# A change to a kernel

A Trainium2 kernel in raw Bass. Each change is traced through the code before it is run; then its result is given, and at the end why.

## The inputs

From the reference program:

~~~python
kernel_name = 'mk_prb_d1_jaxref_r2_8697a6'
~~~

The reference program's inputs, by name, type and shape:

~~~text
L0_attn_x: float32 [4, 1024, 1024]
L0_attn_Wq: float32 [1024, 1024]
L0_attn_bq: float32 [1024]
L0_attn_Wk: float32 [1024, 1024]
L0_attn_bk: float32 [1024]
L0_attn_Wv: float32 [1024, 1024]
L0_attn_bv: float32 [1024]
L0_attn_Wg: float32 [1024, 1024]
L0_attn_bg: float32 [1024]
L0_attn_Wo: float32 [1024, 1024]
L0_attn_bo: float32 [1024]
L0_attn_gn_w: float32 [1024]
L0_attn_gn_b: float32 [1024]
L0_attn_decay: float32 [16]
L0_ffn_weight: float32 [1024, 1024]
L0_ffn_bias: float32 [1024]
L0_ffn_x_tensor_scale: float32 []
~~~

## The kernel

This version passes the check below. Parts that the changes do not touch are left out, as marked.

~~~python
from contextlib import ExitStack
import numpy as np
import concourse.bass as bass
from concourse import mybir
F32 = mybir.dt.float32
F16 = mybir.dt.float16
BF16 = mybir.dt.bfloat16
I32 = mybir.dt.int32
ALU = mybir.AluOpType
ACT = mybir.ActivationFunctionType
AX_X = mybir.AxisListType.X
ds = bass.ds
P = 128
BATCH, SEQ, E = 4, 1024, 1024
HEADS = 16
HD = E // HEADS
PAIRS = HEADS // 2
KT = E // P
HK = KT // 2
GROUP = 512
CH = GROUP // P
GROUPS = BATCH * SEQ // GROUP
VW = HD + 1
SUB = 64
SUBS = GROUP // SUB
BLK = 16
NB = GROUP // BLK
EPS = 1e-5
EXP_BITS = 0x7F800000
F8_MAX, F4_MAX = 448.0, 6.0
RSQRT_SEED = 0x5F3759DF
ROOT_BIAS = float(127 << 22)
# ... lines 33 to 39 stand in the diff
NCONST = sum(n for _, n in CONST_WIDTHS)
START, FIRST, SECOND, MIDDLE, TAIL = range(5)
BODIES = (0, CH, CH, CH * (GROUPS - 2), CH)
PER = {
    "mm0_full": (1, 4, 5, 5, 1), "mm0_free": (1, 4, 5, 5, 1),
    "mm1_full": (1, 4, 5, 6, 1), "mm1_free": (1, 4, 5, 6, 1),
    "t0_full": (0, 5, 5, 5, 1), "t0_free": (1, 5, 5, 5, 1),
    "t1_full": (0, 3, 3, 4, 1), "t1_free": (1, 3, 3, 4, 1),
    "scores_full": (0, 2, 2, 2, 0), "probs_ready": (1, 2, 2, 2, 0),
    "kq_split": (0, 4, 4, 4, 0), "qdec_ready": (0, 2, 2, 2, 0),
    "attn_full": (1, 2, 2, 2, 0), "gstats": (0, 2, 2, 2, 0), "within": (0, 2, 2, 2, 0), "normed": (1, 2, 2, 2, 0),
    "gated": (1, 2, 2, 2, 0), "y_ready": (1, 2, 2, 2, 0),
    "xn_ready": (4, 1, 1, 1, 0), "xq_ready": (1, 1, 1, 1, 0),
# ... lines 53 to 59 stand in the diff
    "w_k": (0, 2, 2, 2, 0), "w_v": (0, 2, 2, 2, 0), "w_q": (0, 2, 2, 2, 0), "w_g": (0, 2, 2, 2, 0),
    "step": (23, 82, 128, 84, 0),
}
DMA = {"xq_moved", "xqf_moved", "f_loaded", "x_moved", "x_loaded", "res_loaded", "out_stored", "late_stored", "w_k", "w_v", "w_q", "w_g"}
PRIMED_PE = ("mm0_full", "mm1_full", "attn_full")
PRIMED_ACT = ("mm0_free", "mm1_free", "t0_free", "t1_free", "normed")
PRIMED_DVE = ("probs_ready", "xq_ready", "f_max", "late_ready")
PRIMED_POOL = ("gated", "y_ready", "xlo_ready")
PRIMED_SP = ("out_stored", "late_stored", "xq_moved", "xqf_moved", "x_moved")
PRIMED = PRIMED_PE + PRIMED_ACT + PRIMED_DVE + PRIMED_POOL + PRIMED_SP
def at(name, phase, body, k):
    unit = 16 if name in DMA else 1
    if phase == START:
        return ((name in PRIMED) + k) * unit
    base = PER[name][START] + sum(PER[name][f] * BODIES[f] for f in range(FIRST, phase))
    return body * (PER[name][phase] * unit) + (base + k) * unit
def bank_uses(phase):
    t0 = ("k0", "u0", "v1", "u1", "g1")
    t1 = ("v0", "k1", "g0")
    return {n: (0, i + 1) for i, n in enumerate(t0)} | {n: (1, i + 1) for i, n in enumerate(t1)}
def mm_use(u, n):
    return 2 * u + 1 + n // 2
def run_phase(eng, phase, body):
# ... lines 83 to 86 left out
    elif phase == FIRST:
        for i in range(CH):
            body(FIRST, i, 0, i, 0)
    else:
        group = {SECOND: 1, TAIL: GROUPS}[phase]
        with eng.Fori(0, BODIES[phase]) as i:
            body(phase, i, group % 2, i, group)
def build(nc, a):
    with ExitStack() as ctx:
        def sb(name, shape, dt=F32):
            return ctx.enter_context(nc.sbuf_tensor(name, shape, dt))
        def bank(name):
            return ctx.enter_context(nc.psum_tensor(name, [P, GROUP], F32))
# ... lines 100 to 114 left out
        maxs = sb("maxs", [P, 53])
# ... lines 116 to 137 left out
        xt = sb("xt", [P, E])
# ... lines 139 to 142 left out
        ftile = sb("ftile", [P, E])
        xqf = sb("xqf", [P, E], BF16)
        res = sb("res", [P, E])
        ls = sb("ls", [P, 20])
        qs = sb("qs", [P, 5, 2 * NB])
        EXTRA, FMAX = SLICES * BATCHES, SLICES * BATCHES + 5
        col = lambda i: cols[:, i:i + 1]
        extra_max = lambda i: alls[:, EXTRA + i:EXTRA + i + 1]
        x_r6, w_ts, w_r6, ffn_scale, out_scale, y_gain, y_least = (col(i) for i in range(7))
        const = {name: consts[:, first:first + n] for name, (first, n) in CONSTS.items()}
        ident, ages, causal, pos, dec_h, dec_c, left, x_ts = (const[name] for name in (
            "ident", "ages", "causal", "pos", "dec_h", "dec_c", "left", "ts"))
        bias = const["bias"].rearrange("p (n r) -> p n r", n=4)
        gnp = const["gnp"].rearrange("p (n r) -> p n r", n=2)
        o_up = o_found[:, 2, :]
        mm = [bank("mm0"), bank("mm1")]
        tp = [bank("tp0"), bank("tp1")]
        banks = {"mm0": mm[0], "mm1": mm[1], "t0": tp[0], "t1": tp[1]}
        four = ctx.enter_context(nc.psum_tensor("four", [P, 4, GROUP], F32))
        sc = [four[:, 0], four[:, 1]]
        ao = [four[:, 2], four[:, 3]]
        s = {name: ctx.enter_context(nc.semaphore(name)) for name in PER}
        const_in = ctx.enter_context(nc.semaphore("const_in"))
        bias_in = ctx.enter_context(nc.semaphore("bias_in"))
        raw_in = [ctx.enter_context(nc.semaphore(f"raw_in{c}")) for c in range(SLICES)]
        stored = [ctx.enter_context(nc.semaphore(f"stored{c}")) for c in range(SLICES)]
        bounded = ctx.enter_context(nc.semaphore("bounded"))
        summed = ctx.enter_context(nc.semaphore("summed"))
        sums_read = ctx.enter_context(nc.semaphore("sums_read"))
# ... lines 172 to 177 stand in the diff
        s["scale_step"] = ctx.enter_context(nc.semaphore("scale_step"))
        hi_done = ctx.enter_context(nc.semaphore("hi_done"))
        lo_done = ctx.enter_context(nc.semaphore("lo_done"))
        masked = ctx.enter_context(nc.semaphore("masked"))
        ages_scaled = ctx.enter_context(nc.semaphore("ages_scaled"))
        tables = ctx.enter_context(nc.semaphore("tables"))
        x_in = [ctx.enter_context(nc.semaphore(f"x_in{j}")) for j in range(CH)]
        bias_sum = ctx.enter_context(nc.semaphore("bias_sum"))
        pe_turn = ctx.enter_context(nc.semaphore("pe_turn"))
        v_ones = ctx.enter_context(nc.semaphore("v_ones"))
        raw = wf[:].rearrange("p a b -> p (a b)").bitcast(F32), yT[:, 1].rearrange("p a b c -> p (a b c)").bitcast(F32)
        raw = [raw[c // 4][:, c % 4 * E:(c % 4 + 1) * E] for c in range(SLICES)]
        def halves(b, c):
            if b == 0 and c < 4:
# ... lines 192 to 197 stand in the diff
        slice_sums = ao[0][:, GROUP - SLICES:GROUP]
        xs = [xt[:], probs[:].rearrange("p a b c -> p (a b c)"), ftile[:], qT[:].rearrange("p a b -> p (a b)")]
        x_banks = [four[:, 2], four[:, 3], four[:, 0], four[:, 1], tp[0], tp[1], mm[0], mm[1]]
        late_res = probs[:].rearrange("p a b c -> p (a b c)")
        def increment(bk, k):
            c = k // 2
            if k % 2 == 0:
                return tp[bk][:, c * VW:(c + 1) * VW]
            first = CH * SUB + c % 2 * VW
            return sc[c // 2][:, first:first + VW]
        block = ctx.enter_context(nc.Block())
        def waiter(eng, phase, body):
            return lambda name, k: eng.wait_ge(s[name], at(name, phase, body, k))
        @block.sync
        def _(sp):
            for name in PRIMED_SP:
                sp.sem_inc(s[name], 16)
            def load_raw(b, c):
                if b:
                    sp.wait_ge(lo_done, SLICES * (b - 1) + c + 1)
                src = a["w_o"][c * P:(c + 1) * P, :] if b == BATCHES - 1 else a["w_" + MATS[c % 4]][2 * b + c // 4]
                sp.dma_start(raw[c], src).then_inc(raw_in[c], 16)
            def store_parts(b, c):
                sp.wait_ge(lo_done, SLICES * b + c + 1)
                for r in (0, PAIRS) if b == 0 and c < 4 else (2 * b + c // 4,):
                    sp.dma_start(a["parts"][c % 4, r].rearrange("p (b x) -> p b x", b=2), halves(b, c))\
                      .then_inc(stored[c], 16)
            def wait_stored(n, r):
                b, u = (0, 0) if r == PAIRS else (r // 2, r % 2)
                sp.wait_ge(stored[4 * u + n], 16 * (b + 1 if u else b + 2))
            sp.dma_start(consts[:], a["consts"]).then_inc(const_in, 16)
            for t in range(CH):
                sp.dma_start(xs[t], a["x"][t * P:(t + 1) * P, :]).then_inc(x_in[t], 16)
            for c in range(SLICES):
                load_raw(0, c)
            for dst, name in ((out_bias[:], "bo"), (res[:], "bf")):
                sp.dma_start(dst, a[name]).then_inc(bias_in, 16)
            def body(phase, i, parity, q, group):
                w = waiter(sp, phase, i)
                rows = ds(group * GROUP - GROUP + q * P, P) if phase != FIRST else None
                def load_x(ahead):
                    first = group * GROUP + GROUP + q * P + ahead * P
                    sp.dma_start(xt[:], a["x"][ds(first, P), :]).then_inc(s["x_loaded"], 16)
# ... lines 241 to 249 stand in the diff
                        sp.dma_start(xnT[:, 1 - parity, j, :, ds(q * P, P)], xhl[:, j, :], transpose=True)\
                          .then_inc(s["x_moved"], 16)
                def move_x():
                    sp.dma_start(xqT[:, 1 - parity, ds(q, 1)].rearrange("p a k t -> p (a k) t"), xq[:],
                                 transpose=True).then_inc(s["xq_moved"], 16)
                def move_f(j):
                    w("xqf_ready", j + 1)
                    sp.dma_start(wf[:, :, ds(q * (2 * P) + j * P, P)], xqf[:], transpose=True)\
                      .then_inc(s["xqf_moved"], 16)
                def load_slice(u, n):
                    w(f"mm{n % 2}_full", mm_use(u, n))
                    if (phase, i, u) == (FIRST, 0, 0):
                        sp.wait_ge(stored[n], 32)
                        sp.wait_ge(lo_done, 4 + n + 1)
                        src, dst = wo[:, :, 4 + n, :], wring[:, n].rearrange("p b k x -> p b (k x)")
                    else:
                        if phase == FIRST:
                            wait_stored(n, q * 2 + u + 1)
                        src = a["parts"][n, ds(q * 2 + u + 1, 1)].rearrange("a p n -> p (a n)")
                        dst = wring[:, n].rearrange("p a b c -> p (a b c)")
                    sp.dma_start(dst, src).then_inc(s["w_" + MATS[n]], 16)
                if phase == TAIL:
                    w("attn_full", 0)
                    w("res_biased", 0)
                    sp.dma_start(late_res, a["x"][rows, :]).then_inc(s["res_loaded"], 16)
                    w("late_stored", 0)
                    sp.wait_ge(s["x_loaded"], at("x_loaded", TAIL, 0, 0))
                    sp.dma_start(xt[:], a["out"][ds(q * P, P), :]).then_inc(s["x_loaded"], 16)
                    w("late_ready", 1)
                    sp.dma_start(a["out"][ds(q * P, P), :], xt[:]).then_inc(s["late_stored"], 16)
                    w("out_ready", 1)
# ... lines 281 to 291 stand in the diff
                                store_parts(i + 1, c)
                            if i + 2 < BATCHES:
                                load_raw(i + 2, c)
                    for n in range(2):
# ... lines 296 to 313 stand in the diff
                    if i == 0:
# ... lines 315 to 330 stand in the diff
                    move_x_parts()
                    load_slice(0, 2)
                    w("xq_ready", 1)
                    load_x(1)
                    load_slice(0, 3)
                    load_slice(1, 0)
                    load_slice(1, 1)
                    move_f(0)
                    load_f(1)
                    load_slice(1, 2)
                    load_slice(1, 3)
                    move_x()
                    w("out_ready", 1)
                    sp.dma_start(a["out"][rows, :], res[:]).then_inc(s["out_stored"], 16)
                    move_f(1)
                    return
                for n in range(4):
                    load_slice(0, n)
                move_x_parts()
                w("xq_ready", 1)
                load_x(1)
                for n in range(4):
                    load_slice(1, n)
                w("out_ready", 1)
                sp.dma_start(a["out"][rows, :], res[:]).then_inc(s["out_stored"], 16)
                move_x()
            sp.wait_ge(s["xT_full"], at("xT_full", START, 0, 2))
            sp.dma_start(xt[:], a["x"][GROUP:GROUP + P, :]).then_inc(s["x_loaded"], 16)
# ... lines 359 to 361 left out
            for phase in (FIRST, SECOND, MIDDLE, TAIL):
                run_phase(sp, phase, body)
            for name in ("out_stored", "late_stored", "w_k", "w_v", "w_q", "w_g"):
                sp.wait_ge(s[name], at(name, TAIL, CH, 0))
            sp.wait_ge(s["x_loaded"], at("x_loaded", TAIL, CH, 0))
        @block.gpsimd
        def _(pool):
# ... lines 369 to 380 left out
            nc.gpsimd.tensor_tensor(out_bias[:], out_bias[:], res[:], ALU.add).then_inc(bias_sum, 1)
            def body(phase, i, parity, q, group):
# ... lines 383 to 402 left out
                def x_lo():
                    w("xhi_ready", 1)
                    nc.gpsimd.tensor_tensor(xhl[:, 1], xt[:], xhl[:, 0], ALU.subtract).then_inc(s["xlo_ready"], 1)
                def add_biases():
# ... lines 407 to 409 left out
                    nc.gpsimd.tensor_tensor(res[:], late_res if phase == TAIL else res[:], out_bias[:],
# ... lines 411 to 424 left out
                if phase == SECOND:
                    add_biases()
                gate_y(1)
            for phase in (FIRST, SECOND, MIDDLE, TAIL):
                run_phase(pool, phase, body)
        @block.scalar
        def _(act):
# ... lines 432 to 444 left out
            def square(b, slices):
                for c in slices:
# ... lines 447 to 451 left out
                    at_slice = SLICES * b + c
                    nc.scalar.activation(halves(b, c)[:, 0].bitcast(BF16), raw[c], ACT.Square,
                                         accum_out=maxs[:, at_slice:at_slice + 1]).then_inc(bounded, 1)
# ... lines 455 to 460 left out
            w = waiter(act, START, 0)
# ... lines 462 to 466 left out
            square(0, range(4, SLICES))
            split_hi(0, range(4, SLICES))
            def body(phase, i, parity, q, group):
# ... lines 470 to 487 left out
                def x_hi():
                    w("x_moved", 0)
                    w("xn_ready", 1)
                    nc.scalar.activation(xhl[:, 0], xt[:], ACT.Copy).then_inc(s["xhi_ready"], 1)
# ... lines 492 to 524 left out
                if phase == FIRST:
# ... lines 526 to 544 left out
            def first_group(evacuate, affine, x_hi, copy_v, decay_k, normalize, i):
                hi = lambda *slices: split_hi(i + 1, slices)
                if i == 1:
                    square(2, range(0, SLICES))
# ... lines 549 to 565 left out
                else:
                    square(1, range(4, SLICES))
# ... lines 568 to 576 left out
                elif i + 2 < BATCHES:
# ... lines 578 to 581 left out
                if 0 < i < BATCHES - 2:
                    square(i + 2, range(4, SLICES))
                normalize(1)
            for phase in (FIRST, SECOND, MIDDLE):
# ... lines 586 to 588 left out
        def _(dve):
            for name in PRIMED_DVE:
                dve.sem_inc(s[name], 1)
            here = {"phase": START, "body": 0, "n": 0, "scale_n": 0}
            def then(ins):
# ... lines 594 to 597 left out
                else:
                    ins.then_inc(s["step"], 1)
                    dve.wait_ge(s["step"], at("step", here["phase"], here["body"], here["n"]))
# ... lines 601 to 620 left out
            def quantize_scales(tile, ts, r6):
                amax, t, e, b, r = (qs[:, j, :] for j in range(5))
                then(V.tensor_reduce(amax, tile[:].rearrange("p (n b) -> p n b", b=BLK), AX_X, ALU.max,
                                     apply_absolute_value=True))
                then(V.tensor_scalar(t, amax, r6, F8_MAX, ALU.mult, ALU.min))
                then(V.tensor_scalar(e.bitcast(I32), t.bitcast(I32), EXP_BITS, None, ALU.bitwise_and))
                then(V.tensor_scalar(e, e, 2.0 ** -6, 1.5 * 2.0 ** 20, ALU.max, ALU.mult))
                then(V.tensor_tensor(t, t, e, ALU.add))
                then(V.tensor_tensor(b, t, e, ALU.subtract))
                then(V.scalar_tensor_tensor(r, b, 0.0, b, ALU.is_equal, ALU.add))
                then(V.tensor_scalar(r, r, ts, None, ALU.mult))
                then(V.reciprocal(r, r))
            def half(tile, h):
                return tile[:, h * GROUP:(h + 1) * GROUP]
            def quantize_half(tile, h, out=xq, done="xq_ready"):
                blocks = lambda z: z.rearrange("p (n b) -> p n b", b=BLK)
                b, r = (qs[:, j, h * NB:(h + 1) * NB].unsqueeze(2).broadcast_to([P, NB, BLK]) for j in (3, 4))
                then(V.tensor_tensor(blocks(xa[:]), blocks(half(tile, h)), r, ALU.mult))
                then(V.tensor_scalar(xa[:], xa[:], F4_MAX, -F4_MAX, ALU.min, ALU.max))
                then(V.tensor_scalar(xm[:].bitcast(I32), xa[:].bitcast(I32), EXP_BITS, None, ALU.bitwise_and))
                then(V.tensor_scalar(xm[:], xm[:], 1.0, 1.5 * 2.0 ** 22, ALU.max, ALU.mult))
                then(V.tensor_tensor(xa[:], xa[:], xm[:], ALU.add))
                then(V.tensor_tensor(xa[:], xa[:], xm[:], ALU.subtract))
                last = V.tensor_tensor(blocks(half(out, h)), blocks(xa[:]), b, ALU.mult)
                if h:
                    last.then_inc(s[done], 1)
                else:
                    then(last)
            def x_lo(t, j):
# ... lines 650 to 652 left out
                V.tensor_tensor(lo, x_banks[2 * t + j][:].rearrange("p (k t) -> p k t", k=HK), hi, ALU.subtract)\
                 .then_inc(s["xnT_ready"], 1)
# ... lines 655 to 661 left out
            def roots(z, sums, number):
                dve.wait_ge(summed, number)
                V.tensor_scalar(z.bitcast(I32), sums.bitcast(I32), 1, None, ALU.logical_shift_right)\
                 .then_inc(sums_read, 1)
                dve.wait_ge(sums_read, number)
# ... lines 667 to 702 left out
            def output_scales(number):
# ... lines 704 to 708 left out
                then(V.tensor_reduce(out_scale, z, AX_X, ALU.max))
                then(V.reciprocal(z[:, 0:1], out_scale))
                V.tensor_scalar(high, y_low, z[:, 0:1], None, ALU.mult).then_inc(scales, 1)
            def split_lo(b, slices):
                for c in slices:
                    dve.wait_ge(hi_done, SLICES * b + c + 1)
                    scale = o_up[:, c:c + 1] if b == BATCHES - 1 else up[:, b, c // 4, c % 4:c % 4 + 1]
                    part = halves(b, c)
                    V.scalar_tensor_tensor(part[:, 1], raw[c], scale, part[:, 0], ALU.mult, ALU.subtract)\
                     .then_inc(lo_done, 1)
# ... lines 719 to 722 left out
            for j, src in enumerate((gnp[:, 0, :], gnp[:, 1, :], bias[:, 3, :], bias[:, 0, :], bias[:, 2, :])):
                last = V.tensor_reduce(maxs[:, EXTRA + j:EXTRA + j + 1], src, AX_X, ALU.max,
                                       apply_absolute_value=True)
            then(last)
            V.tensor_copy(spread.rearrange("p (j x) -> p j x", x=P),
                          maxs[:, EXTRA:FMAX].unsqueeze(2).broadcast_to([P, NEXTRA, P])).then_inc(row_max, 1)
            V.memset(ones[:], 1.0).then_inc(ones_set, 1)
            V.memset(state[:], 0.0)
            then(V.memset(v1[:], 1.0))
            then(V.tensor_scalar(x_r6, x_ts, F4_MAX, None, ALU.mult))
            then(V.reciprocal(x_r6, x_r6))
# ... lines 734 to 741 left out
            then(last)
            dve.wait_ge(row_turned, 1)
            then(V.tensor_reduce(alls[:, EXTRA:FMAX], turned.rearrange("p (j x) -> p j x", x=P), AX_X, ALU.max))
            then(V.tensor_scalar(var, mv[:, :, 1:2].rearrange("p t x -> p (t x)"), EPS, None, ALU.add))
            rsqrt(y, var, t4)
            for t in range(CH):
                V.tensor_scalar(xs[t], xs[t], mv[:, t, 0:1], y[:, t:t + 1], ALU.subtract, ALU.mult)\
                 .then_inc(s["xn_ready"], 1)
            w = waiter(dve, START, 0)
            then(V.tensor_scalar(y_gain, extra_max(0), HD ** 0.5, extra_max(1), ALU.mult, ALU.add))
            then(V.tensor_scalar(y_least, extra_max(2), 1.0, y_gain, ALU.add, ALU.mult))
            then(V.tensor_scalar(y_gain, y_gain, E ** 0.5, None, ALU.mult))
            dve.wait_ge(tables, 1)
            then(V.tensor_scalar(kfac[:], kfac[:], HD ** -0.5, None, ALU.mult))
            for t in range(CH):
                for j in range(2):
                    x_lo(t, j)
                if t == 1:
                    dve.wait_ge(masked, 1)
                    in_scales(lambda: slice_scales(0, slice(0, 1), 1))
            split_lo(0, range(0, 4))
            in_scales(lambda: slice_scales(0, slice(1, 2), 2))
            split_lo(0, range(4, SLICES))
            dve.wait_ge(bias_sum, 1)
            assert here["n"] == PER["step"][START], ("start", here["n"])
            def spread_f_max():
                in_scales(lambda: then(V.tensor_reduce(w_ts, maxs[:, FMAX:FMAX + KT], AX_X, ALU.max)))
                V.tensor_copy(f_row[:], w_ts.broadcast_to([P, P])).then_inc(f_spread, 1)
            def weight_scales():
                dve.wait_ge(f_turned, 1)
                dve.wait_ge(summed, BATCHES + 1)
                then(V.tensor_reduce(w_ts, f_max_turned, AX_X, ALU.max))
                then(V.tensor_scalar(w_ts, w_ts, 1.0 / (F8_MAX * F4_MAX), None, ALU.mult))
                then(V.tensor_scalar(w_r6, w_ts, F4_MAX, None, ALU.mult))
                then(V.tensor_tensor(ffn_scale, w_ts, x_ts, ALU.mult))
                then(V.reciprocal(w_r6, w_r6))
            def body(phase, i, parity, q, group):
                w = waiter(dve, phase, i)
                enter(phase, i)
                uses = bank_uses(phase)
                if phase == TAIL:
                    w("x_loaded", 1)
                    w("late_full", 2)
                    for h in range(2):
                        V.scalar_tensor_tensor(half(xt, h), sc[h], ffn_scale, half(xt, h), ALU.mult, ALU.add)\
                         .then_inc(s["late_added"], 1)
                    w("late_added", 2)
                    V.tensor_copy(ls[:, 18:19], ls[:, 15:16]).then_inc(s["late_ready"], 1)
                    emit_half(w, 0, "mm0", 1)
                    emit_linear(w, 0, "mm1", 1)
                    emit_half(w, 1, "t0", 1)
                    emit_linear(w, 1, "t1", 1, "t0", 1)
# ... lines 794 to 815 left out
                        then(V.scalar_tensor_tensor(state[:, k + 1], state[:, k], decay, increment(bk, k),
                                                    ALU.mult, ALU.add))
                    V.scalar_tensor_tensor(pair, state[:, SUBS - 1], decay, increment(bk, SUBS - 1),
                                           ALU.mult, ALU.add).then_inc(s[f"t{bk}_free"], 1)
                def group_norm(u):
                    w("attn_full", u + 1)
                    w("normed", u)
                    d, m, m2, clip, y, t, v = (gs[:, j, :] for j in range(7))
                    part = lambda j: gst[:, :, j:j + 1].rearrange("p g x -> p (g x)")
                    for h in range(2):
                        for c in range(CH):
                            g = h * CH + c
                            last = V.bn_stats(gst[:, g, :], ao[h][:, c * VW:c * VW + HD])
                    then(last)
                    sums = four[:, 2:4, 0:CH * VW].rearrange("p h (c x) -> p h c x", c=CH)[:, :, :, HD]
                    V.tensor_copy(clip.rearrange("p (h c) -> p h c", h=2), sums)
                    V.tensor_tensor(d, part(1), part(4), ALU.subtract)
                    V.tensor_tensor(m, part(1), part(4), ALU.add)
                    then(V.tensor_tensor(m2, part(2), part(5), ALU.add))
                    V.tensor_tensor(clip, clip, clip, ALU.mult)
                    then(V.scalar_tensor_tensor(d, d, 0.25, d, ALU.mult, ALU.mult))
                    V.tensor_scalar(clip, clip, 1.0, EPS, ALU.max, ALU.mult)
                    then(V.scalar_tensor_tensor(v, m2, 1.0 / HD, d, ALU.mult, ALU.add))
# ... lines 839 to 851 stand in the diff
                    else:
                        in_scales(lambda: output_scales(i + 3))
                def f_half(h):
                    quantize_half(ftile, h, xqf, "xqf_ready")
                def f_scales(j):
                    w("f_loaded", j + 1)
                    quantize_scales(ftile, w_ts, w_r6)
                    w("xqf_moved", j)
                if phase == FIRST:
                    if i == CH - 1:
                        spread_f_max()
# ... lines 863 to 888 stand in the diff
                    states(1)
# ... lines 890 to 896 stand in the diff
                layernorm(xt[:])
                w("xn_ready", 1)
                quantize_scales(xt, x_ts, x_r6)
                w("xq_moved", 0)
                quantize_half(xt, 0)
                quantize_half(xt, 1)
                if phase == SECOND:
                    f_scales(0)
                mask_scores(0)
                if phase == SECOND:
                    f_half(0)
                states(0)
                if phase == SECOND:
                    f_half(1)
                group_norm(0)
                if phase == SECOND:
                    f_scales(1)
                mask_scores(1)
                if phase == SECOND:
                    f_half(0)
                states(1)
                emit_half(w, 0, "mm0", 5)
                if phase == MIDDLE:
                    emit_linear(w, 0, "mm1", 5)
                group_norm(1)
                if phase == SECOND:
# ... lines 923 to 933 left out
            def emit_half(w, h, bank, use):
                o = half(res, h)
# ... lines 936 to 940 left out
            def emit_linear(w, h, bank, use, after="mm0", after_use=None):
                o = half(res, h)
                w(f"{after}_free", use if after_use is None else after_use)
                w(f"{bank}_full", use)
                V.scalar_tensor_tensor(o, banks[bank][:], ffn_scale, o, ALU.mult, ALU.add)\
                 .then_inc(s[f"{bank}_free"], 1)
            def emit_done(w, name, use):
                w(name, use)
                V.tensor_copy(ls[:, 19:20], ls[:, 15:16]).then_inc(s["out_ready"], 1)
            run_phase(dve, FIRST, body)
            for phase in (SECOND, MIDDLE, TAIL):
                run_phase(dve, phase, body)
        @block.tensor
        def _(pe):
            for name in PRIMED_PE:
                pe.sem_inc(s[name], 1)
            MM = nc.tensor.matmul
            def sum_slices(b, first, count):
                pe.wait_ge(bounded, SLICES * b + first + count)
                at_batch = slice(SLICES * b + first, SLICES * b + first + count)
                MM(slice_sums[:, first:first + count], ones[:], maxs[:, at_batch], start=True, stop=True)\
                    .then_inc(summed, 1)
            pe.wait_ge(const_in, 16)
            w = waiter(pe, START, 0)
            pe.wait_ge(row_max, 1)
            for j in range(NEXTRA):
                last = nc.tensor.transpose(turned[:, j * P:(j + 1) * P], spread[:, j * P:(j + 1) * P], ident)
# ... lines 968 to 983 stand in the diff
                y = yT[:, 1 - parity]
                n = 0
                for k in range(KT):
                    for yj, wj in ((0, 0), (0, 1), (1, 0)):
                        last = MM(out[:], y[:, yj, k, ds(q * P, P)],
                                  wo[:, wj, k, h * GROUP:(h + 1) * GROUP], start=(n == 0), stop=(n == 3 * KT - 1))
                        n += 1
                last.then_inc(s[f"{bank}_full"], 1)
            def linear(out, parity, q, h):
                xs = xqT[:, 1 - parity, ds(q, 1)].rearrange("p a k t -> p (a k) t")
                for k in range(KT):
                    last = MM(out, xs[:, k, :], wf[:, k, h * GROUP:(h + 1) * GROUP],
                              start=(k == 0), stop=(k == KT - 1))
                return last
            def finish_linear(w, parity, q, h, bank, use):
                w(f"{bank}_free", use - 1)
                pe.wait_ge(s["xqf_moved"], at("xqf_moved", MIDDLE, 0, 0))
                linear(banks[bank][:], parity, q, h).then_inc(s[f"{bank}_full"], 1)
            def body(phase, i, parity, q, group, last_g=True):
                w = waiter(pe, phase, i)
                if phase == FIRST:
                    last_g = i > 0
                uses = bank_uses(phase)
                def transpose_g(u, back=0):
                    bk, use = uses[f"g{u}"]
                    w("normed", u + 1 - 2 * back)
                    w(f"t{bk}_free", use - 1 - 5 * back)
                    for c in range(CH):
                        last = nc.tensor.transpose(tp[bk][:, c * P:(c + 1) * P], work[:, c * P:(c + 1) * P], ident)
                    last.then_inc(s[f"t{bk}_full"], 1)
                if phase == TAIL:
                    pe.wait_ge(s["xq_moved"], i * 16 + at("xq_moved", TAIL, 0, 1 - CH))
# ... lines 1016 to 1022 left out
                    pe.wait_ge(s["y_ready"], at("y_ready", TAIL, 0, 0))
# ... lines 1024 to 1026 left out
                def project(u, n):
                    use = mm_use(u, n)
                    if (phase, i, u) == (FIRST, 0, 0):
                        pe.wait_ge(lo_done, n + 1)
                    else:
                        w("w_" + MATS[n], u)
                    w(f"mm{n % 2}_free", use - 1)
                    j = 0
                    for k in range(KT):
                        for wj, xj in ((0, 0), (0, 1), (1, 0)):
                            last = MM(mm[n % 2][:], wring[:, n, wj, k, :], xnT[:, parity, xj, k, :],
                                      start=(j == 0), stop=(j == 3 * KT - 1))
                            j += 1
                    last.then_inc(s[f"mm{n % 2}_full"], 1)
# ... lines 1041 to 1047 left out
                def scores(u):
                    w("kq_split", 2 * u + 2)
                    w("probs_ready", u)
                    pe.sem_inc(pe_turn, 1)
                    for c in range(CH):
                        for kj, qj in ((0, 0), (0, 1), (1, 0)):
                            for par in range(2):
                                for h in range(2):
                                    r, out = slice(h * HD, (h + 1) * HD), slice(par * SUB, (par + 1) * SUB)
                                    at_t = slice(c * P + par * SUB, c * P + (par + 1) * SUB)
                                    last = MM(sc[h][out, c * SUB:(c + 1) * SUB], kparts[r, kj, at_t],
                                              qparts[r, qj, at_t], start=(kj + qj == 0), stop=(kj == 1))
                    last.then_inc(s["scores_full"], 1)
# ... lines 1061 to 1073 left out
                    last.then_inc(s[f"t{bk}_full"], 1)
                tokens = lambda k: slice(k % 2 * SUB, (k % 2 + 1) * SUB)
                columns = lambda k: slice(k // 2 * VW, (k // 2 + 1) * VW)
                def attend_within(u):
                    w("normed", u)
                    pe.sem_inc(pe_turn, 1)
                    for k in range(SUBS):
                        for h in range(2):
                            last = MM(ao[h][tokens(k), columns(k)], probs[tokens(k), h, k // 2, 0:SUB],
                                      v1[tokens(k), k // 2, h, :], start=(k < 2), stop=False, skip_group_check=True)
                    last.then_inc(s["within"], 1)
                def attend_earlier(u):
                    w("qdec_ready", u + 1)
                    b, n = uses[f"u{u}"]
                    w(f"t{b}_free", n)
                    w("within", u + 1)
                    pe.sem_inc(pe_turn, 1)
                    for k in range(1 if parity == 0 else 0, SUBS):
                        for h in range(2):
                            r = slice(h * HD, (h + 1) * HD)
                            last = MM(ao[h][tokens(k), columns(k)], qT[r, u, k * SUB:(k + 1) * SUB], state[r, k],
                                      start=False, stop=True, skip_group_check=True)
                    last.then_inc(s["attn_full"], 1)
# ... lines 1097 to 1102 stand in the diff
                    if i == CH - 1:
                        pe.wait_ge(f_spread, 1)
                        nc.tensor.transpose(f_max_turned, f_row[:], ident).then_inc(f_turned, 1)
                    sum_slices(i + 1, 0, SLICES)
                if last_g:
                    transpose_g(1, 1)
                project(0, 2)
                transpose_kv(0, "v", vT, 1)
# ... lines 1111 to 1121 stand in the diff
                attend_within(0)
                transpose_kv(1, "k", kT, 0)
                project(1, 2)
                attend_earlier(0)
                transpose_kv(1, "v", vT, 1)
# ... lines 1127 to 1135 stand in the diff
                finish_half(w, parity, q, 0, "mm0", 5)
                transpose_g(0)
                state_increments(1)
                attend_within(1)
                if phase == MIDDLE:
                    finish_linear(w, parity, q, 0, "mm1", 5)
                    finish_half(w, parity, q, 1, "t1", 4)
                else:
                    finish_half(w, parity, q, 1, "mm1", 5)
                attend_earlier(1)
                if phase == MIDDLE:
                    finish_linear(w, parity, q, 1, "mm1", 6)
            run_phase(pe, FIRST, body)
            pe.wait_ge(lo_done, SLICES * BATCHES)
            run_phase(pe, SECOND, body)
            run_phase(pe, MIDDLE, body)
            for i in range(BODIES[TAIL]):
                body(TAIL, i, 0, i, GROUPS, last_g=(i == 0))
def kernel(**inputs):
    import concourse.bacc as bacc
    from concourse.bass_utils import run_bass_kernel_spmd
    g = {k: np.asarray(v) for k, v in inputs.items()}
    p = "L0_attn_"
# ... lines 1159 to 1179 left out
    arrays = {
# ... lines 1181 to 1184 left out
        "w_f": np.ascontiguousarray(g["L0_ffn_weight"]), "w_o": np.ascontiguousarray(g[p + "Wo"]),
# ... lines 1186 to 1199 left out
~~~

## The check

Each version is built for the chip and then run in the instruction-level simulator with its race detector on. The run must end, and the outputs must be finite and agree with the reference within bounds. A version can fail by a data race, a semaphore race, a deadlock, NaN or inf, wrong values, a read of memory that it has not written, or a refusal by the build. The simulator fills memory that was never written with NaN and refuses most reads of bytes that still belong to an earlier tile.

## Change 1, to the kernel above

~~~diff
--- before.py
+++ after.py
@@ -33,7 +33,7 @@
 MATS = ("k", "v", "q", "g")
 SLICES = 2 * len(MATS)
 BATCHES = PAIRS // 2 + 1
-F_TILES = ((0, 1, 2), (3, 4, 5), (6, 7), ())
+F_TILES = (((0,), (1,)), ((2, 3), (4,)), ((5, 6), (7,)), ((), ()))
 CONST_WIDTHS = (("ident", P), ("ages", SUB), ("causal", SUB), ("pos", P), ("dec_h", HEADS), ("dec_c", PAIRS),
                 ("left", 1), ("ts", 1), ("bias", 4 * PAIRS), ("gnp", 2 * (PAIRS + 1)))
 CONSTS = {name: (sum(n for _, n in CONST_WIDTHS[:i]), n) for i, (name, n) in enumerate(CONST_WIDTHS)}
@@ -53,7 +53,7 @@
     "xhi_ready": (8, 1, 1, 1, 0), "xlo_ready": (1, 1, 1, 1, 0), "xT_full": (8, 0, 0, 0, 0), "xnT_ready": (8, 0, 0, 0, 0),
     "f_max": (1, 2, 0, 0, 0),
     "res_biased": (0, 0, 1, 1, 1), "out_ready": (0, 0, 1, 1, 1), "late_full": (0, 0, 0, 0, 2), "late_added": (0, 0, 0, 0, 2), "late_ready": (1, 0, 0, 0, 1),
-    "xqf_ready": (0, 0, 2, 0, 0), "xqf_moved": (1, 0, 2, 0, 0), "f_loaded": (0, 2, 2, 0, 0),
+    "xqf_ready": (0, 0, 2, 0, 0), "xqf_moved": (1, 0, 2, 0, 0), "f_loaded": (0, 0, 2, 0, 0),
     "xq_moved": (1, 1, 1, 1, 0), "x_moved": (1, 2, 2, 2, 0),
     "x_loaded": (1, 1, 1, 1, 1), "res_loaded": (0, 0, 1, 1, 1),
     "out_stored": (1, 0, 1, 1, 1), "late_stored": (1, 0, 0, 0, 1),
@@ -172,6 +172,7 @@
         ones_set = ctx.enter_context(nc.semaphore("ones_set"))
         row_max = ctx.enter_context(nc.semaphore("row_max"))
         row_turned = ctx.enter_context(nc.semaphore("row_turned"))
+        f_in = [ctx.enter_context(nc.semaphore(f"f_in{j}")) for j in range(2)]
         f_spread = ctx.enter_context(nc.semaphore("f_spread"))
         f_turned = ctx.enter_context(nc.semaphore("f_turned"))
         scales = ctx.enter_context(nc.semaphore("scales"))
@@ -192,6 +193,7 @@
                 return wring[:, c].rearrange("p b k x -> p b (k x)")
             return wo[:, :, c, :]
         NEXTRA = FMAX - EXTRA
+        f_bufs = [ftile, res]
         spread = gate[:].rearrange("p a b -> p (a b)")[:, 0:NEXTRA * P]
         turned = four[:, 0:2].rearrange("p b x -> p (b x)")[:, 0:NEXTRA * P]
         f_max_turned = ao[0][:, CH * VW:CH * VW + P]
@@ -241,9 +243,11 @@
                 def load_f(j):
                     sp.dma_start(ftile[:], a["w_f"][ds(q * (2 * P) + j * P, P), :]).then_inc(s["f_loaded"], 16)
                 def load_f_raw(t):
-                    if t:
-                        sp.wait_ge(s["f_max"], at("f_max", START, 0, t))
-                    sp.dma_start(ftile[:], a["w_f"][t * P:(t + 1) * P, :]).then_inc(s["f_loaded"], 16)
+                    if t > 1:
+                        sp.wait_ge(s["f_max"], at("f_max", START, 0, t - 1))
+                    elif t == 1:
+                        sp.wait_ge(bias_sum, 1)
+                    sp.dma_start(f_bufs[t % 2][:], a["w_f"][t * P:(t + 1) * P, :]).then_inc(f_in[t % 2], 16)
                 def move_x_parts():
                     w("xlo_ready", 1)
                     for j in range(2):
@@ -281,11 +285,9 @@
                     sp.dma_start(a["out"][rows, :], res[:]).then_inc(s["out_stored"], 16)
                     return
                 if phase == FIRST:
-                    f_tiles = iter(F_TILES[i])
-                    def next_f():
-                        for f in f_tiles:
+                    def load_fs(tiles):
+                        for f in tiles:
                             load_f_raw(f)
-                            break
                     def pass_on(slices):
                         for c in slices:
                             if i + 1 < BATCHES - 1:
@@ -296,18 +298,18 @@
                         if i == 0:
                             load_raw(1, 4 + n)
                         load_slice(0, n)
+                    load_fs(F_TILES[i][0])
                     if i == 0:
                         load_raw(1, 6)
                         load_raw(1, 7)
-                    next_f()
                     load_slice(0, 2)
                     if i == 0:
                         for c in range(4, SLICES):
                             store_parts(0, c)
+                    else:
+                        pass_on(range(0, 4))
+                    load_slice(0, 3)
                     move_x_parts()
-                    load_slice(0, 3)
-                    if i > 0:
-                        pass_on(range(0, 4))
                     w("xq_ready", 1)
                     move_x()
                     load_x(1)
@@ -315,16 +317,16 @@
                         pass_on(range(0, 4))
                     load_slice(1, 0)
                     load_slice(1, 1)
-                    next_f()
                     pass_on(range(4, SLICES))
                     load_slice(1, 2)
-                    next_f()
+                    load_fs(F_TILES[i][1])
                     load_slice(1, 3)
                     return
+                if phase == SECOND:
+                    w("f_max", 0)
                 w("out_stored", 0)
                 sp.dma_start(res[:], a["x"][rows, :]).then_inc(s["res_loaded"], 16)
                 if phase == SECOND:
-                    w("f_max", 0)
                     load_f(0)
                     load_slice(0, 0)
                     load_slice(0, 1)
@@ -839,13 +841,11 @@
                     then(V.tensor_tensor(v, v, clip, ALU.add))
                     rsqrt(y, v, t)
                     V.scalar_tensor_tensor(m, m, -0.5, y, ALU.mult, ALU.mult).then_inc(s["gstats"], 1)
-                f_tiles = iter(F_TILES[i]) if phase == FIRST else ()
-                def find_f_max():
-                    for f in f_tiles:
-                        dve.wait_ge(s["f_loaded"], at("f_loaded", START, 0, f + 1))
-                        V.tensor_reduce(maxs[:, FMAX + f:FMAX + f + 1], ftile[:], AX_X, ALU.max,
+                def find_f_max(tiles):
+                    for f in tiles:
+                        dve.wait_ge(f_in[f % 2], 16 * (f // 2 + 1))
+                        V.tensor_reduce(maxs[:, FMAX + f:FMAX + f + 1], f_bufs[f % 2][:], AX_X, ALU.max,
                                         apply_absolute_value=True).then_inc(s["f_max"], 1)
-                        break
                 def scale_batch():
                     if i + 1 < BATCHES - 1:
                         in_scales(lambda: slice_scales(i + 1, slice(0, 2), i + 3))
@@ -863,26 +863,28 @@
                     w("x_loaded", 0)
                     layernorm(xt[:])
                     w("xn_ready", 1)
-                    quantize_scales(xt, x_ts, x_r6)
-                    w("xq_moved", 0)
-                    quantize_half(xt, 0)
                     if i == CH - 1:
                         in_scales(weight_scales)
                     if i:
                         scale_batch()
-                        split_lo(i + 1, range(0, 6))
+                    quantize_scales(xt, x_ts, x_r6)
+                    w("xq_moved", 0)
+                    if i:
+                        split_lo(i + 1, range(0, 4))
+                    quantize_half(xt, 0)
+                    if i:
+                        split_lo(i + 1, range(4, 6))
                     mask_scores(0)
+                    if i:
+                        split_lo(i + 1, range(6, SLICES))
+                    quantize_half(xt, 1)
                     if i == 0:
                         scale_batch()
-                    quantize_half(xt, 1)
-                    if i:
-                        split_lo(i + 1, range(6, SLICES))
                     states(0)
-                    find_f_max()
+                    find_f_max(F_TILES[i][0])
                     if i == 0:
                         split_lo(1, range(0, 4))
                     group_norm(0)
-                    find_f_max()
                     if i == 0:
                         split_lo(1, range(4, 6))
                     mask_scores(1)
@@ -890,7 +892,7 @@
                     if i == 0:
                         split_lo(1, range(6, SLICES))
                     group_norm(1)
-                    find_f_max()
+                    find_f_max(F_TILES[i][1])
                     assert here["n"] == PER["step"][phase], (phase, here["n"])
                     return
                 w("x_loaded", 0)
@@ -968,16 +970,15 @@
             last.then_inc(row_turned, 1)
             for t in range(CH):
                 w("xn_ready", t + 1)
+                if t == 2:
+                    pe.wait_ge(ones_set, 1)
+                    pe.wait_ge(s["xnT_ready"], 1)
+                    sum_slices(0, 0, 4)
                 for j in range(2):
                     for k in range(HK):
                         last = nc.tensor.transpose(x_banks[2 * t + j][:, k * P:(k + 1) * P],
                                                    xs[t][:, (j * HK + k) * P:(j * HK + k + 1) * P], ident)
                     last.then_inc(s["xT_full"], 1)
-            pe.wait_ge(ones_set, 1)
-            pe.wait_ge(s["xnT_ready"], 1)
-            sum_slices(0, 0, 4)
-            pe.wait_ge(sums_read, 1)
-            sum_slices(0, 4, 4)
             def finish_half(w, parity, q, h, bank, use):
                 w(f"{bank}_free", use - 1)
                 out = banks[bank]
@@ -1097,6 +1098,9 @@
                 pe.wait_ge(s["xnT_ready"], 2 * CH)
                 pe.wait_ge(s["x_moved"], group * (CH * 2 * 16) + 16)
                 project(0, 0)
+                if phase == FIRST and i == 0:
+                    pe.wait_ge(sums_read, 1)
+                    sum_slices(0, 4, 4)
                 project(0, 1)
                 if phase == FIRST and i:
                     w("normed", 0)
@@ -1111,11 +1115,11 @@
                 transpose_kv(0, "k", kT, 0)
                 project(0, 3)
                 project(1, 0)
+                scores(0)
+                project(1, 1)
                 if phase == FIRST and i == 0:
                     pe.wait_ge(sums_read, 2)
                     sum_slices(1, 0, SLICES)
-                scores(0)
-                project(1, 1)
                 state_increments(0)
                 if phase == FIRST:
                     pe.wait_ge(sums_read, i + 3)
@@ -1127,9 +1131,9 @@
                 project(1, 3)
                 scores(1)
                 if phase == FIRST:
-                    transpose_g(0)
                     state_increments(1)
                     attend_within(1)
+                    transpose_g(0)
                     attend_earlier(1)
                     return
                 pe.wait_ge(s["y_ready"], group * (2 * CH) + 1)
~~~

### Trace

1. Inventory, in diff order.
- `F_TILES` becomes pairs of lists per body. `PER["f_loaded"]` loses its FIRST count.
- Two new semaphores, `f_in[0..1]`. `f_bufs = [ftile, res]`.
- SP: `load_f_raw` alternates the two buffers, with new waits on `f_max` and `bias_sum`. `load_fs` replaces `next_f`. `load_slice(0, 3)`, `pass_on` and `move_x_parts` change order. In SECOND, `w("f_max", 0)` moves ahead of the `res` load.
- DVE: `find_f_max(tiles)` reads `f_bufs`, waits on `f_in`, and is called twice per body. `weight_scales`, `scale_batch`, `split_lo` and the `quantize_*` calls change order.
- PE: `sum_slices(0,0,4)` goes before the transposes of t=2, and `sum_slices(0,4,4)` after the first `project(0,0)`. `sum_slices(1,…)` goes after `project(1,1)`, and `transpose_g(0)` after `attend_within(1)`.

2. Semaphore totals for f.
`f_max` holds 1 (primed) after START. FIRST adds 1+1, 2+1, 2+1, 0 = 8, so the end value is 9. `at("f_max", SECOND, 0, 0)` is 1 + 2*4 = 9, so SP loads `res` in SECOND only after tile 7 is reduced. `f_loaded` is not primed. Its SECOND waits start from base 0, and FIRST no longer increments it. The counts agree.

3. Can a load overwrite an unread tile?
- Tile 0 goes to `ftile`, which was `xs[2]`. SP has passed `load_slice(0,1)`, a wait on `mm1_full` from `project(0,1)`, and matmuls complete in order. The transposes that read `xs[2]` are therefore over.
- Tile 1 goes to `res`, whose `bf` is read by Pool's add. `sp.wait_ge(bias_sum, 1)` closes that.
- Tile 2 waits for f_max 2 (tile 0 reduced), tile 3 for 3 (tile 1), tile 4 for 4, and so on to tile 7, which waits for 7 (tile 5). Each buffer is free at its load.
- `f_in[f % 2]` has one load in flight at a time. Tile 7 waits for 16*4 = 64, its fourth load. Clean.
Whether a hidden declaration places scratch in `res` during FIRST is not shown.

4. Do these waits form a cycle?
In body 1 SP waits at tile 3 for tile 1's reduction, which is at the end of DVE's body 0. That needs `attend_earlier(1)` of body 0, issued by PE before body 1. Tile 4 needs tile 2's reduction, after `states(0)` of body 1. SP has by then issued its body's slices up to `load_slice(1,2)`. Tiles 5, 6 and 7 need tiles 3, 4 and 5, all earlier in DVE's order than tile 7's own reduction. No cycle appears.

5. `sum_slices(0,0,4)` at t=2.
`slice_sums` is the last 8 columns of `four[:, 2]`, which is `x_banks[0]`. `xnT_ready >= 1` means `x_lo(0,0)` has read that bank and its `hi`. Banks for t=2 and t=3 are tp0, tp1, mm0 and mm1, so no later x transpose touches it. It also waits on `bounded >= 4`. If ACT squared slices 0..3 only after converting all eight x banks this would hang; those ACT lines are left out. DVE asks for `summed` 1 after t=1, consistent with the new place.

6. `sum_slices(0,4,4)` after `project(0,0)`.
That projection needs `lo_done >= 1` and `xnT_ready >= 8`. DVE gives both before waiting for `summed` 2. The printed `square(0, range(4, SLICES))` raises `bounded` to 8. `sums_read` 1 precedes the write, so DVE has finished with the first columns. SP's `lo_done` 5..8 waits follow later on SP and are satisfiable.

7. `sum_slices(1, …)` after `project(1,1)`.
DVE's `scale_batch` in body 0 now follows `mask_scores(0)` and `quantize_half(xt, 1)`. PE needs `scores(0)` and then `project(1,1)`, whose slice comes from `load_slice(0,1)`, already issued. The kept wait on `sums_read >= i + 3` still guards `attend_within(0)` from starting over that bank. No fault.

8. SP and DVE reordering in bodies 1 to 3.
`pass_on(range(0,4))` before `load_slice(0,3)` needs the first four `split_lo`. These now come after `w("xq_moved", 0)`, satisfied by the previous body's move. `project(1,3)` is the only consumer of `load_slice(0,3)`, and the `split_lo` calls do not depend on it in the printed lines. `xq_ready` comes later, while its SP wait still follows `pass_on(range(0,4))`. `weight_scales` waits on `f_turned`, and PE transposes `f_row` with no new dependence on the quantize work.

9. `transpose_g(0)` after `attend_within(1)`.
It uses t1 use 3, while `state_increments(1)` uses t0 use 4. They are different banks, and the `normed` order is kept.

10. New neighbours on DVE around the last f tile.
The reduction is `V.tensor_reduce(maxs[:, FMAX + f:FMAX + f + 1], …).then_inc(s["f_max"], 1)`, with no DVE wait after it. The reader is `spread_f_max`: `in_scales(lambda: then(V.tensor_reduce(w_ts, maxs[:, FMAX:FMAX + KT], …)))`. Previously tile 7 was reduced after `group_norm(0)` of body 2, and many `then(...)` waits, in `group_norm(1)` for instance, followed before body 3.
Now `F_TILES[2][1] = (7,)`. Body 2 ends with `group_norm(1)`, `find_f_max((7,))`, an assert and a return. Body 3 begins with `w`, `enter`, closures, and `if i == CH - 1: spread_f_max()`, ahead of `w("x_loaded", 0)`.

11. Does something order column FMAX+7's write before that read?
`then` places its wait after the instruction it wraps, so the wait on the reading reduce comes too late. The preceding `then` waits belong to `group_norm(1)`, before the write. DVE never waits on `f_max` in printed lines; only SP does. The page "VectorE: DVE Perf Modes" in the Trainium skill says the DRAIN does not make a same-engine read-after-write safe and that a semaphore or an intervening op is what removes the stale read. Here the ops are adjacent. The bodies of `enter` and `in_scales` are left out; a wait inside them on an already-reached step count would not cover this write, as the reduce increments only `f_max`.

12. Weighing.
The f buffers, counts and PE moves hold. Tile 7's maximum is written and read by consecutive Vector instructions with nothing ordering them, on every schedule, since FIRST is unrolled. The race detector should report it on `maxs`. The possible hang of step 5 rests on hidden lines and ranks below. The forecast is a data race.

Verdict before the run: it fails with a data race (chance of passing: 14 in 100).

### Result

The version failed with a data race.

~~~text
RaceCondition: Single-core race (core 0)
READ(maxs) without proper synchronization with prior op WRITE(maxs) which is DVE instruction #528, but this READ is only synchronized with DVE instructions through #526.
Prior Instruction I-5432 : DVE TensorReduce wait:S[f_in1]>=64 out=[dt.float32@maxs_set+52:[[53, 128], [1, 1]]] in=[dt.float32@res_set:[[1024, 128], [1, 1024]]] op=AluOpType.max axis=AxisListType.X apply_absolute_value=True  update:S[f_max]++1
Current Instruction I-5433 : DVE TensorReduce out=[dt.float32@cols_set+1:[[7, 128], [1, 1]]] in=[dt.float32@maxs_set+45:[[53, 128], [1, 8]]] op=AluOpType.max axis=AxisListType.X  update:S[scale_step]++1
~~~

## Trying a fix

Steps 10 and 11 found it: I-5432, DVE #528, is tile 7's reduce into `maxs` column 52; I-5433 is the `spread_f_max` reduce over columns 45 to 52, synchronized only through #526. DVE must wait for `f_max` 9 (one primed, eight tiles) before reading.

~~~diff
--- before.py
+++ after.py
@@ -768,4 +768,5 @@
             assert here["n"] == PER["step"][START], ("start", here["n"])
             def spread_f_max():
+                dve.wait_ge(s["f_max"], at("f_max", START, 0, KT))
                 in_scales(lambda: then(V.tensor_reduce(w_ts, maxs[:, FMAX:FMAX + KT], AX_X, ALU.max)))
                 V.tensor_copy(f_row[:], w_ts.broadcast_to([P, P])).then_inc(f_spread, 1)
~~~

`at("f_max", START, 0, KT)` is 1 + 8 = 9, reached only when all eight tile reductions have completed, so column 52 is written before it is read. All eight precede the wait in DVE's own order, so it cannot deadlock, and it changes no `step` count. The remaining risk is a later fault that the race hid, perhaps in the reordered PE or SP work resting on left-out lines; the printed lines show none. Chance of passing: 85 in 100.

The patched version passed the check.

The pass confirms that one DVE wait closes the race, and that no second fault behind it shows in the simulator; the patched version was not run on a chip. The wait cures the fault: it counts all eight tile reductions, and of these only tile 7's lacked a covering wait. It gives up only the back-to-back issue of the two reductions and keeps the whole change.

## Why change 1 failed

The deciding rule is on the page "VectorE: DVE Perf Modes" of the Trainium skill: the DRAIN after a Vector instruction does not make a same-engine read-after-write safe. By that page a chip could read a stale last maximum and derive a wrong `w_ts`; not run.

Before the change tile 7 was reduced after `group_norm(0)` of body 2. The `then` waits of `group_norm(1)` stood between that write and the read.

The trace in hindsight. Steps 10 and 11 decided it, and the message shows that the left-out `enter` and `in_scales` add no covering wait. Step 5 rested on left-out ACT lines; the patched version passes with that order unchanged, which settles the feared hang. Step 3's doubt about hidden scratch in `res` is settled the same way, for the simulator only. Step 7 also leaned on partly hidden lines, and the pass bears it out.

To carry over. When a move brings a Vector instruction that writes a tensor closer to a later Vector instruction that reads it, in the same body or in the next, look for a wait between them that covers the write. Program order on the engine is not such a wait, and waits that used to lie between the two may have been what ordered them.
